# A change to a kernel

A Trainium2 kernel in raw Bass. Each change is traced through the code before it is run; then its result is given, and at the end why.

## The inputs

From the reference program:

~~~python
kernel_name = 'mk_macaron_d1_jaxref_r8_7475c8'
~~~

The reference program's inputs, by name, type and shape:

~~~text
L0_attn_x: float32 [2, 512, 256]
L0_attn_Wq: float32 [256, 128]
L0_attn_Wk: float32 [256, 128]
L0_attn_Wkg1: float32 [256, 16]
L0_attn_Wkg2: float32 [16, 128]
L0_attn_bkg2: float32 [128]
L0_attn_Wv: float32 [256, 256]
L0_attn_Wg: float32 [256, 256]
L0_attn_bg: float32 [256]
L0_attn_Wo: float32 [256, 256]
L0_attn_ln1_w: float32 [256]
L0_attn_ln2_w: float32 [256]
L0_attn_W1: float32 [256, 704]
L0_attn_W3: float32 [256, 704]
L0_attn_W2: float32 [704, 256]
L0_ffn_weight: float32 [256, 256]
L0_ffn_bias: float32 [256]
~~~

## The kernel

This version passes the check below. Parts that the changes do not touch are left out, as marked.

~~~python
from contextlib import ExitStack
import numpy as np
import concourse.bass as bass
from concourse import mybir
F32 = mybir.dt.float32
F32R = mybir.dt.float32r
BF16 = mybir.dt.bfloat16
I32 = mybir.dt.int32
ALU = mybir.AluOpType
ACT = mybir.ActivationFunctionType
AX = mybir.AxisListType
P = 128
B, L, D = 2, 512, 256
KC = D // P
NT = L // P
H = 16
KD = D // 2 // H
HD = D // H
RANK = 16
HID = 704
NH = 6
LAST = HID - (NH - 1) * P
OCT = P // H
QMAX = 127.0
ROUND = 12582912.0
EPS = 1e-5
NORMALIZER = 16.0
KSCALE = float(D // H) ** -0.5
STAGES = 3
VB = 10
AHEAD = 5
PIECES = [("v0", 256), ("v1", 256), ("k", 256), ("q", 256), ("g0", 256), ("g1", 256)]
FULL = HID - LAST
PIECES2 = [("o", 512), ("w1a", FULL), ("w3a", FULL), ("w1b", FULL), ("w3b", FULL), ("wl", 4 * LAST),
           ("w2a", 768), ("w2b", 768)]
PE_FIRST = ("ffn", "xnT", "v", "z", "k", "q", "g", "mean", "var", "wo", "up", "down")
def schedule():
    def pe(*stage):
        return ("pe", *stage)
    def split(*names):
        return [("split", p) for p in names]
    def halves(kind, *where):
        return [(kind, *where, 0), (kind, *where, 1)]
    s = [("consts",), ("quant", 1, 0, 0), ("xqT", 1, 0, 0), ("wquant",), pe("ffn", 1, 0, 0),
         ("quant", 1, 0, 1), ("xqT", 1, 0, 1), pe("ffn", 1, 0, 1), ("small",), *split("v0", "v1", "k"),
         ("ffn", 1, 0, 0), ("reload", 0), ("reload", 1), ("moments", 0, 0), ("ffn", 1, 0, 1), ("moments", 0, 1),
         *split("q", "g0", "g1"),
         ("norm1", 0, 0), ("norm1", 0, 1), ("gatew",),
         pe("xnT", 1, 0, 0), pe("xnT", 1, 0, 1), ("xnT", 1, 0, 0), ("xnT", 1, 0, 1), *split("o", "w1a", "w3a"),
         pe("v", 0, 0), pe("z", 0), pe("k", 0), pe("v", 0, 1), pe("q", 0), pe("g", 0, 0), pe("g", 0, 1),
         ("v", 0, 0), *[("load", 0, d) for d in range(OCT)],
         ("quant", 1, 1, 0), ("z", 0), ("k", 0), ("decay", 0), ("v", 0, 1),
         *[("load", 0, d) for d in range(OCT, VB)], *split("w1b"),
         *[("kv", 0, d) for d in range(AHEAD)],
         ("quant", 1, 1, 1), ("g", 0, 0), ("g", 0, 1),
         ("xqT", 1, 1, 0), pe("ffn", 1, 1, 0), ("xqT", 1, 1, 1), pe("ffn", 1, 1, 1), ("xin", 0, 0), ("xin", 0, 1)]
    def total(b, d):
        s.append(("sum", b, d))
        n = b * HD + d + VB
        if n < 2 * HD:
            s.append(("load", *divmod(n, HD)))
    def scans(b, sides):
        for d in range(HD):
            if d + AHEAD < HD:
                s.append(("kv", b, d + AHEAD))
            s.append(("scan", b, d))
            s.extend(sides[d])
            if d >= LAG:
                total(b, d - LAG)
            if d == OCT + LAG:
                s.append(("ocopy", b, 0))
        for d in range(HD - LAG, HD):
            total(b, d)
        s.append(("ocopy", b, 1))
    scans(0, [
        [],
        [("ffn", 1, 1, 0)],
        [("moments", 1, 0), ("ffn", 1, 1, 1)],
        [("moments", 1, 1)],
        [("norm1", 1, 0), pe("xnT", 1, 1, 0)],
        [("norm1", 1, 1), pe("xnT", 1, 1, 1)],
        [("xnT", 1, 1, 0)],
        [("xnT", 1, 1, 1), pe("v", 1, 0), pe("z", 1)],
        [("v", 1, 0), pe("k", 1), *split("w3b")],
        [("z", 1), pe("v", 1, 1)],
        [("k", 1), ("v", 1, 1), pe("q", 1)],
        [("decay", 1), pe("g", 1, 0)],
        [("g", 1, 0), pe("g", 1, 1)],
        [("g", 1, 1)],
        [],
        [],
    ])
    s.extend(("kv", 1, d) for d in range(AHEAD))
    scans(1, [
        [pe("mean", 0), ("silug", 0)],
        [("mean", 0)],
        [pe("var", 0), ("xin", 1, 0), ("xin", 1, 1)],
        [("var", 0), *split("wl")],
        [],
        [("gate", 0)],
        [pe("wo", 0, 0), pe("wo", 0, 1)],
        [("wo", 0, 0)],
        [("wo", 0, 1), *split("w2a")],
        [("norm2", 0, 0), pe("xnT", 2, 0, 0)],
        [("norm2", 0, 1), pe("xnT", 2, 0, 1)],
        [("xnT", 2, 0, 0), *split("w2b")],
        [("xnT", 2, 0, 1), pe("up", 0, 0)],
        [("up", 0, 0), pe("up", 0, 1)],
        [("up", 0, 1), pe("down", 0, 0), pe("up", 0, 2)],
        [("up", 0, 2), pe("down", 0, 1)],
    ])
    s += [pe("mean", 1), pe("up", 0, 3), ("mean", 1), ("up", 0, 3), pe("var", 1), pe("down", 0, 2), pe("up", 0, 4), ("silug", 1),
          ("up", 0, 4), pe("down", 0, 3), ("var", 1), pe("up", 0, 5), ("up", 0, 5), ("gate", 1), pe("down", 0, 4),
          pe("wo", 1, 0), pe("wo", 1, 1), ("skip", 0, 0), ("skip", 0, 1), pe("down", 0, 5),
          ("wo", 1, 0), ("wo", 1, 1), ("norm2", 1, 0), ("norm2", 1, 1), pe("xnT", 2, 1, 0), pe("xnT", 2, 1, 1),
          ("down", 0, 0), ("quant", 2, 0, 0), ("xqT", 2, 0, 0),
          ("xnT", 2, 1, 0), ("xnT", 2, 1, 1), pe("up", 1, 0), ("up", 1, 0), ("down", 0, 1), pe("ffn", 2, 0, 0),
          pe("up", 1, 1), ("quant", 2, 0, 1), ("xqT", 2, 0, 1), ("up", 1, 1), ("ffn", 2, 0, 0), ("skip", 1, 0), ("skip", 1, 1)]
    for n in range(2, NH):
        s += [pe("down", 1, n - 2), pe("up", 1, n), ("up", 1, n)]
        if n == 2:
            s += [pe("ffn", 2, 0, 1)]
        if n == 3:
            s += [("ffn", 2, 0, 1)]
    s += [pe("down", 1, NH - 2), pe("down", 1, NH - 1),
          ("down", 1, 0), ("quant", 2, 1, 0), ("xqT", 2, 1, 0), ("down", 1, 1), pe("ffn", 2, 1, 0), ("quant", 2, 1, 1), ("xqT", 2, 1, 1),
          ("ffn", 2, 1, 0), pe("ffn", 2, 1, 1), ("ffn", 2, 1, 1)]
    return s
LAG = 2
SCHEDULE = schedule()
def nth(*stage):
    same = [s for s in SCHEDULE if s[0] == stage[0]]
    return same.index(stage) + 1
def bank_plan():
    uses, turn = [], 0
    def take(key, numbers):
        nonlocal turn
        uses.append((key, numbers[turn % len(numbers)]))
        turn += 1
    for s in SCHEDULE:
        if s[0] == "pe":
            s = s[1:]
        elif s[0] in PE_FIRST:
            continue
        kind = s[0]
        after = kind in ("mean", "var", "wo", "up") or kind in ("xqT", "ffn", "xnT") and s[1] == 2
        b = s[2] if kind in ("xqT", "ffn", "xnT") else s[1] if kind in (*PE_FIRST, "decay", "sum") else 0
        free = [[6, 7], [4, 5]][b] if after else [[6, 7, 4, 5], [6, 7]][b]
        if kind == "wquant":
            take(("wqT",), free)
            take(("ws",), free)
        elif kind == "gatew":
            take(("lowT",), free)
            take(("low",), free)
        elif kind in ("xqT", "ffn", "xnT", "v", "k", "mean", "var", "wo", "z", "g"):
            take(s, free)
        elif kind == "decay":
            uses.append((("a", b), (1, 3)[b]))
        elif kind == "q":
            uses.append((s, (0, 2)[b]))
        elif kind == "up":
            if s[2] < NH - 1:
                take(("upa", *s[1:]), free)
                take(("upb", *s[1:]), free)
            else:
                take(("upab", b), free)
        elif kind == "down" and s[2] == 0:
            uses.extend((("x2", b, j), 2 * b + j) for j in range(2))
        elif kind == "sum" and s[2] % OCT == 0:
            uses.append((("o", b, s[2] // OCT), 4 + s[2] // OCT))
    plan, fills, last = {}, [0] * 8, [None] * 8
    for key, number in uses:
        fills[number] += key[0] != "o"
        plan[key] = (number, fills[number], last[number])
        last[number] = key
    return plan
PLAN = bank_plan()
def macaron_block(nc, x, Wq, Wk, Wkg1, Wkg2, bkg2, Wv, Wg, bg, Wo, ln1_w, ln2_w, W1, W3, W2,
                  ffn_weight, ffn_bias, out):
    ctx = ExitStack()
    with ctx:
        def sb(name, shape, dt=F32):
            return ctx.enter_context(nc.sbuf_tensor(name, shape, dt))
        def sem(name):
            return ctx.enter_context(nc.semaphore(name))
        x_in = sb("x_in", [P, NT, D])
        x1 = sb("x1", [P, B, NT, D])
        xin = sb("xin", [P, B, NT, D])
        cen = sb("cen", [P, NT, D])
        nrm = sb("nrm", [P, NT, D])
        xq = sb("xq", [P, NT, D], BF16)
        xqT = sb("xqT", [P, KC, L], BF16)
        xT_hi = sb("xT_hi", [P, KC, L], F32R)
        xT_lo = sb("xT_lo", [P, KC, L], F32R)
# ... lines 195 to 198 left out
        gs = sb("gs", [P, B, 2, L])
        kv = sb("kv", [P, VB, L])
        oc = sb("oc", [P, 2, L])
        osq = sb("osq", [P, 2, L])
# ... lines 203 to 211 left out
        W = {}
# ... lines 213 to 225 left out
        half_bias = sb("half_bias", [P, D])
        kg1 = sb("kg1", [P, KC, RANK])
        kg1T = sb("kg1T", [RANK, KC, P])
        kg2 = sb("kg2", [RANK, P])
        bz = sb("bz", [P, 1])
        bgc = sb("bgc", [P, 2])
        lnw = sb("lnw", [P, 2, KC])
        epsc = sb("epsc", [P, 1])
        wst = sb("wst", [P, 8])
        half_exp = sb("half_exp", [P, 2, 2])
        stats = sb("stats", [P, NT, 6])
        mv = sb("mv", [P, B, NT, 2])
        var = sb("var", [P, B, NT])
        amax = sb("amax", [P, B, NT])
        xs = sb("xs", [P, B, NT])
# ... lines 241 to 246 left out
        bank = [ctx.enter_context(nc.psum_tensor(f"bank{i}", [P, L], F32)) for i in range(8)]
# ... lines 248 to 253 left out
        w_loaded = sem("w_loaded")
        small_loaded = sem("small_loaded")
        bias_loaded = sem("bias_loaded")
        kg_loaded = sem("kg_loaded")
        const_step = sem("const_step")
        wq_ready = sem("wq_ready")
# ... lines 260 to 285 left out
        v_ready = sem("v_ready")
        v_spread = [sem(f"v_spread{i}") for i in range(VB)]
        k_ready = sem("k_ready")
        abs_ready = sem("abs_ready")
# ... lines 290 to 319 left out
        def read_by(key):
# ... lines 321 to 327 left out
            if kind == "low":
                return gw_lo_ready, 1
            if kind == "xqT":
                return xqT_ready, nth(*key)
            if kind == "ffn":
                return ffn_read, nth(*key)
            if kind == "xnT":
                return xT_lo_ready, 2 * nth(*key)
            if kind == "v":
# ... lines 337 to 343 left out
            if kind in ("q", "a"):
                return qs_ready, HD * (b + 1)
            if kind == "o":
                return o_ready, 2 * key[1] + key[2] + 1
            if kind == "mean":
                return oc_ready, 2 * b + 2
            if kind == "var":
                return lnvar_ready, b + 1
            if kind == "wo":
                return res_ready, nth(*key)
            if kind == "upa":
                return silu_ready, nth("up", *key[1:])
            if kind == "upb":
                return hid_ready, nth("up", *key[1:])
            if kind == "upab":
                return hid_ready, nth("up", b, NH - 1)
            if kind == "x2":
                return x2_ready, nth("down", *key[1:])
        def to_fill(eng, key):
            number, _, former = PLAN[key]
            if former:
                eng.wait_ge(*read_by(former))
            return bank[number], filled[number]
        def complete(eng, key):
            number, fills, _ = PLAN[key]
            eng.wait_ge(filled[number], fills)
            return bank[number]
        def former_hid_used(eng, i):
            b, n = divmod(i - 2, NH)
            if n < NH - 1:
                eng.wait_ge(h_lo_ready, (NH - 1) * b + n + 1)
            else:
                eng.wait_ge(last_lo_ready, b + 1)
        def piece_source(name):
            kc = lambda w, a, b: w.rearrange("(k p) n -> p k n", p=P)[:, :, a:b]
            if name in ("v0", "v1", "g0", "g1"):
                w, k = (Wv, Wg)[name[0] == "g"], int(name[1])
                return [(0, w[k * P:k * P + P, :], slice(0, P))]
# ... lines 382 to 385 left out
            if name == "o":
                w = Wo.rearrange("(h d) n -> d h n", d=HD)
                return [(t * D, w[t * OCT:t * OCT + OCT], slice(0, P)) for t in range(2)]
            if name in ("w1a", "w1b"):
                k = "ab".index(name[2])
                return [(0, W1[k * P:k * P + P, 0:FULL], slice(0, P))]
            if name in ("w3a", "w3b"):
                k = "ab".index(name[2])
                return [(0, W3[k * P:k * P + P, 0:FULL], slice(0, P))]
            if name == "wl":
                return [((2 * k + i) * LAST, w[k * P:k * P + P, FULL:HID], slice(0, P))
                        for k in range(KC) for i, w in enumerate((W1, W3))]
            if name == "w2a":
                return [(0, W2[0:3 * P, :].rearrange("(n p) c -> p n c", p=P), slice(0, P))]
            return [(0, W2[3 * P:5 * P, :].rearrange("(n p) c -> p n c", p=P), slice(0, P)),
                    (2 * D, W2[5 * P:HID, :], slice(LAST, P)),
                    (2 * D, W2[5 * P:HID, :], slice(0, LAST))]
        ALLP = PIECES + PIECES2
        COLS = dict(ALLP)
        PIECE_NO = {name: i for i, (name, _) in enumerate(ALLP)}
        def piece_views(name, split, source):
            if name in ("v0", "v1", "g0", "g1"):
                return (split.rearrange("p (d h) -> p d h", h=H), source.rearrange("p (h d) -> p d h", d=HD))
            return split, source
        def piece_dma(eng, name):
            i = PIECE_NO[name]
            slot = i % STAGES
            if i >= STAGES:
                eng.wait_ge(stage_hi, i - STAGES + 1)
                eng.wait_ge(stage_lo, i - STAGES + 1)
            for col, src, parts in piece_source(name):
                dst = stage[parts, slot, col:col + int(np.prod(src.shape)) // (parts.stop - parts.start)]
                if len(src.shape) == 3 and name != "o":
                    dst = dst.rearrange("p (k n) -> p k n", k=src.shape[1])
                eng.dma_start(dst, src).then_inc(staged[slot], 16)
        def staged_count(name):
            i = PIECE_NO[name]
            return 16 * sum(len(piece_source(ALLP[j][0])) for j in range(i % STAGES, i + 1, STAGES))
        block = ctx.enter_context(nc.Block())
        @block.sync
        def _(sync):
# ... lines 427 to 431 left out
            for s in SCHEDULE:
                if s[0] == "split":
                    i = PIECE_NO[s[1]] + STAGES
                    if i < len(ALLP):
                        piece_dma(sync, ALLP[i][0])
                elif s[0] == "reload":
                    j = s[1]
                    sync.wait_ge(centered, j + 1)
                    sync.wait_ge(xb_ready, j + 1)
                    sync.dma_start(x_in[:, 2 * j:2 * j + 2, :],
                                   x[1, j * D:j * D + D, :].rearrange("(i p) c -> p i c", p=P)
                                   ).then_inc(x_loaded[j], 16)
                elif s[0] == "load":
                    _, b, d = s
                    n = b * HD + d
                    t, c = divmod(d, OCT)
                    sync.wait_ge(v_ready, 2 * b + t + 1)
                    if n >= VB:
                        sync.wait_ge(summed, n - VB + 1)
                    src = v_sb[c * H:c * H + H, t, :]
                    sync.dma_start(kv[:, n % VB, :], src.unsqueeze(1).broadcast_to([H, KD, L])
                                   ).then_inc(v_spread[n % VB], 16)
                elif s[0] == "ffn" and s[1] == 2:
                    _, _, b, j = s
                    sync.wait_ge(y_ready, 2 * b + j + 1)
# ... lines 457 to 461 left out
        def _(pool):
# ... lines 463 to 470 left out
            pool.memset(zeros[:, :], 0.0)
            pool.wait_ge(const_step, 6)
            pool.tensor_copy(ident_bf[:, :], ident[:, :]).then_inc(const_step, 1)
            pool.wait_ge(bias_loaded, 16)
            pool.tensor_scalar(half_bias[:, :], half_bias[:, :], 0.5, 0.0, ALU.mult, ALU.add).then_inc(const_step, 1)
            pool.wait_ge(const_step, 8)
            steps = 0
            def step():
                nonlocal steps
                steps += 1
                return steps
            for s in SCHEDULE:
                if s[0] == "split":
                    name = s[1]
                    i, cols = PIECE_NO[name], COLS[name]
                    slot = i % STAGES
                    hi, lo = W[name]
                    pool.wait_ge(staged[slot], staged_count(name))
                    pool.wait_ge(stage_hi, i + 1)
                    out_view, in_view = piece_views(name, lo[:, :], stage[:, slot, 0:cols])
                    hi_view, _ = piece_views(name, hi[:, :], stage[:, slot, 0:cols])
                    pool.tensor_tensor(out_view, in_view, hi_view.bitcast(F32), ALU.subtract).then_inc(stage_lo, 1)
                elif s[0] == "quant":
                    _, st, b, j = s
                    tiles = slice(2 * j, 2 * j + 2)
                    bias = half_bias[:, :].unsqueeze(1).broadcast_to([P, 2, D])
                    if st == 1:
                        pool.wait_ge(x_loaded[j], 16 * (b + 1))
                        pool.tensor_tensor(x1[:, b, tiles, :], x_in[:, tiles, :], bias, ALU.add).then_inc(xb_ready, 1)
                    else:
                        pool.wait_ge(x2_ready, 2 * b + j + 1)
                        pool.tensor_tensor(xin[:, b, tiles, :], x1[:, b, tiles, :], bias, ALU.add
                                           ).then_inc(x2b_ready, 1)
                elif s[0] == "small":
                    pool.dma_start(kg1[:, :, :], Wkg1.rearrange("(k p) n -> p k n", p=P)).then_inc(kg_loaded, 16)
                    pool.dma_start(kg2[:, :], Wkg2).then_inc(kg_loaded, 16)
                    pool.dma_start(bz[:, :], bkg2.unsqueeze(1)).then_inc(small_loaded, 16)
                    for i, w in enumerate((ln1_w, ln2_w)):
                        pool.dma_start(lnw[:, i, :], w.rearrange("(k p) -> p k", p=P), allow_slow_non_contiguous=True
                                       ).then_inc(small_loaded, 16)
                    for t in range(2):
                        pool.dma_start(bgc[:, t:t + 1], bg.rearrange("(h d) -> d h", d=HD)[t * OCT:t * OCT + OCT, :].unsqueeze(2),
                                       allow_slow_non_contiguous=True).then_inc(small_loaded, 16)
                elif s[:2] == ("pe", "ffn"):
                    _, _, st, b, j = s
                    tiles = slice(2 * j, 2 * j + 2)
                    pool.wait_ge(moments_ready, nth(*s[1:]))
                    pool.tensor_scalar(var[:, b, tiles], mv[:, b, tiles, 1], 1.0, EPS, ALU.mult, ALU.add
                                       ).then_inc(pool_step, 1)
                    pool.wait_ge(pool_step, step())
                    pool.tensor_tensor(var[:, b, tiles], var[:, b, tiles], half_exp[:, 0, :], ALU.pow
                                       ).then_inc(pool_step, 1)
                    pool.wait_ge(pool_step, step())
                    pool.tensor_tensor(xs[:, b, tiles], amax[:, b, tiles], var[:, b, tiles], ALU.mult
                                       ).then_inc(pool_step, 1)
                    pool.wait_ge(pool_step, step())
                    pool.tensor_scalar(xs[:, b, tiles], xs[:, b, tiles], 1.0 / QMAX, 1e-12, ALU.mult, ALU.max
                                       ).then_inc(xs_ready, 1)
                elif s[0] == "moments":
                    _, b, j = s
                    tiles = slice(2 * j, 2 * j + 2)
                    pool.wait_ge(nvar_ready, 2 * b + j + 1)
                    pool.tensor_tensor(nrs[:, b, j, :, :], nvar[:, b, j, :, :], half_exp[:, :, :], ALU.pow
                                       ).then_inc(nrs_ready, 1)
                    pool.wait_ge(nrs_ready, 2 * b + j + 1)
                    pool.tensor_tensor(nmr[:, b, tiles], mv[:, b, tiles, 0], nrs[:, b, j, 0, :], ALU.mult
                                       ).then_inc(pool_step, 1)
                    pool.wait_ge(pool_step, step())
                    pool.tensor_scalar(nmr[:, b, tiles], nmr[:, b, tiles], -1.0, 0.0, ALU.mult, ALU.add
                                       ).then_inc(nmr_ready, 1)
                elif s[0] == "kv":
                    _, b, d = s
                    n = b * HD + d
                    pool.wait_ge(k_ready, b + 1)
                    pool.wait_ge(v_spread[n % VB], 16 * (n // VB + 1))
                    pool.tensor_tensor(kv[:, n % VB, :], kv[:, n % VB, :], k_sb[:, b, :], ALU.mult
                                       ).then_inc(kv_ready, 1)
                elif s[0] == "var":
                    b = s[1]
                    pool.wait_ge(g_ready, 2 * b + 2)
                    pool.wait_ge(osq_ready, 2 * b + 2)
                    for t in range(2):
                        pool.tensor_tensor(oc[:, t, :], oc[:, t, :], gs[:, b, t, :], ALU.mult).then_inc(sg_ready, 1)
                elif s[0] == "wo":
                    _, b, j = s
                    tiles = slice(2 * j, 2 * j + 2)
                    pool.wait_ge(ssum_ready, NT * b + 2 * j + 2)
                    pool.tensor_scalar(mrs[:, b, tiles], ssum[:, b, tiles], 1.0 / D, EPS, ALU.mult, ALU.add
                                       ).then_inc(pool_step, 1)
                    pool.wait_ge(pool_step, step())
                    pool.tensor_tensor(mrs[:, b, tiles], mrs[:, b, tiles], half_exp[:, 0, :], ALU.pow
                                       ).then_inc(mrs_ready, 1)
                elif s[0] == "skip":
                    _, b, j = s
                    tiles = slice(2 * j, 2 * j + 2)
                    pool.wait_ge(res_ready, 2 * b + j + 1)
                    pool.tensor_tensor(x1[:, b, tiles, :], x1[:, b, tiles, :], xin[:, b, tiles, :], ALU.add
                                       ).then_inc(skip_ready, 1)
                elif s[0] == "up" and s[2] < NH - 1:
                    _, b, n = s
                    i = b * NH + n
                    pool.wait_ge(h_hi_ready, i + 1)
                    pool.tensor_tensor(h_lo[:, n, :], hid[:, i % 2, :], h_hi[:, n, :].bitcast(F32), ALU.subtract
                                       ).then_inc(h_lo_ready, 1)
        @block.scalar
        def _(act):
            act.dma_start(w_in[:, :, :], ffn_weight.rearrange("(j p) c -> p j c", p=P)).then_inc(w_loaded, 16)
            act.dma_start(half_bias[:, :], ffn_bias.unsqueeze(0).broadcast_to([P, D])).then_inc(bias_loaded, 16)
            steps = 0
            act.preload_act_table_set("natural_log_exp_and_others")
            for s in SCHEDULE:
                if s[0] == "split":
                    name = s[1]
                    i, cols = PIECE_NO[name], COLS[name]
                    slot = i % STAGES
                    act.wait_ge(staged[slot], staged_count(name))
                    out_view, in_view = piece_views(name, W[name][0][:, :], stage[:, slot, 0:cols])
                    act.activation(out_view, in_view, ACT.Copy).then_inc(stage_hi, 1)
                elif s[0] == "wquant":
                    pb = complete(act, ("wqT",))
                    act.activation(wqT[:, :, :].rearrange("p k n -> p (k n)"), pb[:, 0:D].bitcast(BF16),
                                   ACT.Copy).then_inc(wqT_ready, 1)
                    pb = complete(act, ("ws",))
                    act.activation(half_ws[:, :], pb[:, 0:D], ACT.Copy, scale=0.5).then_inc(ws_ready, 1)
                elif s[0] == "gatew":
                    pb = complete(act, ("lowT",))
                    act.activation(kg1T[:, :, :].rearrange("p k n -> p (k n)"), pb[0:RANK, 0:D], ACT.Copy
                                   ).then_inc(kg1T_ready, 1)
                    pb = complete(act, ("low",))
                    act.activation(W["gw"][0][:, :], pb[:, 0:D], ACT.Copy).then_inc(gw_hi_ready, 1)
                elif s[0] == "xqT":
                    _, st, b, j = s
                    n = nth(*s)
                    pb = complete(act, s)
                    if n > 2:
                        complete(act, [q for q in SCHEDULE if q[0] == "ffn"][n - 3])
                    act.activation(xqT[:, :, j * D:j * D + D], pb[:, 0:D].bitcast(BF16).rearrange(
                        "p (k n) -> p k n", k=KC), ACT.Copy).then_inc(xqT_ready, 1)
                elif s[0] == "xin":
                    _, b, j = s
                    act.wait_ge(nmr_ready, 2 * b + j + 1)
                    for c in range(2):
                        i = 2 * j + c
                        act.activation(xin[:, b, i, :], x1[:, b, i, :], ACT.Identity, scale=nrs[:, b, j, 0, c:c + 1],
                                       bias=nmr[:, b, i:i + 1]).then_inc(xin_ready, 1)
                elif s[0] == "xnT":
                    _, st, b, j = s
                    n = nth(*s)
                    pb = complete(act, s)
                    if n == 1:
                        act.wait_ge(small_loaded, 16 * 5)
                    if n > 2 and j == 0:
                        complete(act, [("g", 0, 1), ("g", 1, 1), ("upab", 0)][(n - 1) // 2 - 1])
                    for k in range(KC):
                        act.activation(xT_hi[:, k, j * D:j * D + D], pb[:, k * D:k * D + D], ACT.Identity,
                                       scale=lnw[:, st - 1, k:k + 1]).then_inc(xT_hi_ready, 1)
                elif s[0] == "v":
                    _, b, t = s
                    pb = complete(act, s)
                    if b:
                        act.wait_ge(kv_ready, (t + 1) * OCT)
                    act.activation(v_sb[:, t, :], pb[:, :], ACT.Copy).then_inc(v_ready, 1)
                elif s[0] == "z":
                    b = s[1]
                    pb = complete(act, s)
                    if b:
                        act.wait_ge(gl_ready, 1)
                        act.preload_act_table_set("natural_log_exp_and_others")
                    act.activation(lg[:, :], pb[:, :], ACT.Abs, bias=bz[:, :]).then_inc(abs_ready, 1)
                    act.wait_ge(abs_ready, b + 1)
                    act.activation(lg[:, :], lg[:, :], ACT.Exp, scale=-1.0).then_inc(scalar_step, 1)
                    steps += 1
                    act.wait_ge(scalar_step, steps)
                    act.activation(lg[:, :], lg[:, :], ACT.Ln, bias=1.0).then_inc(ln_ready, 1)
                elif s[0] == "decay":
                    b = s[1]
                    act.wait_ge(gl_ready, b + 1)
# ... lines 648 to 653 left out
                elif s[0] == "g":
                    _, b, t = s
                    pb = complete(act, s)
                    act.activation(gs[:, b, t, :], pb[:, :], ACT.Identity, bias=bgc[:, t:t + 1]
                                   ).then_inc(graw_ready, 1)
                elif s[0] == "silug":
                    b = s[1]
                    act.wait_ge(graw_ready, 2 * b + 2)
                    for t in range(2):
                        act.activation(gs[:, b, t, :], gs[:, b, t, :], ACT.Silu).then_inc(g_ready, 1)
                elif s[0] == "ocopy":
                    _, b, t = s
                    act.wait_ge(summed, b * HD + (t + 1) * OCT)
                    if b:
                        act.wait_ge(oT_lo_ready, 2 * b)
                    act.activation(oc[:, t, :], bank[4 + t][:, :], ACT.Copy).then_inc(o_ready, 1)
                elif s[0] == "mean":
                    b = s[1]
                    for t in range(2):
                        act.wait_ge(oc_ready, 2 * b + t + 1)
                        act.activation(osq[:, t, :], oc[:, t, :], ACT.Square).then_inc(osq_ready, 1)
                elif s[0] == "var":
                    b = s[1]
                    pb = complete(act, s)
# ... lines 678 to 680 left out
                    act.activation(osq[:, 0, :], osq[:, 0, :], ACT.Exp, scale=-0.5).then_inc(orstd_ready, 1)
                elif s[0] == "gate":
                    b = s[1]
                    if b:
                        complete(act, ("wo", b - 1, 1))
                    for t in range(2):
                        act.wait_ge(on_ready, 2 * b + t + 1)
                        act.activation(oT_hi[:, t, :], oc[:, t, :], ACT.Copy).then_inc(oT_hi_ready, 1)
                elif s[0] == "wo":
                    _, b, j = s
                    act.wait_ge(res_ready, 2 * b + j + 1)
                    if b and j == 0:
                        act.wait_ge(ssum_ready, NT)
                    for i in range(2 * j, 2 * j + 2):
                        act.activation(squares[:, i, :], xin[:, b, i, :], ACT.Square,
                                       accum_out=ssum[:, b, i:i + 1]).then_inc(ssum_ready, 1)
                elif s[0] == "up":
                    _, b, n = s
                    i = b * NH + n
                    if i >= 2:
                        act.wait_ge(hid_ready, i - 1)
                    if n < NH - 1:
                        pb = complete(act, ("upa", b, n))
                        act.activation(sil[:, i % 2, :], pb[:, :], ACT.Silu).then_inc(silu_ready, 1)
                        r = slice(0, P)
                    else:
                        pb = complete(act, ("upab", b))
                        r = slice(LAST, P)
                        act.activation(sil[r, i % 2, :], pb[0:LAST, :], ACT.Silu).then_inc(silu_ready, 1)
                    act.wait_ge(hid_ready, i + 1)
                    if b and n == 0:
                        complete(act, ("x2", b - 1, 1))
                    act.activation(h_hi[r, n, :], hid[r, i % 2, :], ACT.Copy).then_inc(h_hi_ready, 1)
        @block.tensor
        def _(pe):
            def product3(dst, lhs, rhs, first, last):
                pe.matmul(dst, lhs[0], rhs[0], start=first, stop=False)
                pe.matmul(dst, lhs[0], rhs[1], start=False, stop=False)
                return pe.matmul(dst, lhs[1], rhs[0], start=False, stop=last)
            def project(key, pieces):
                pb, full = to_fill(pe, key)
                for k in range(KC):
                    mm = product3(pb[:, :], pieces[k], (xT_hi[:, k, :], xT_lo[:, k, :]), k == 0, k == KC - 1)
                mm.then_inc(full, 1)
            def both(name, a, b):
                return (W[name][0][:, a:b], W[name][1][:, a:b])
            pe.wait_ge(const_step, 7)
            for s in SCHEDULE:
                if s[0] == "pe":
                    s = s[1:]
                elif s[0] in PE_FIRST:
                    continue
                if s[0] == "wquant":
                    pe.wait_ge(wq_ready, 1)
                    pb, full = to_fill(pe, ("wqT",))
# ... lines 736 to 742 left out
                    pe.matmul(pb[:, 0:D], ones[:, :], wdiag[:, :, :].rearrange("p j n -> p (j n)"),
                              start=True, stop=True).then_inc(full, 1)
                elif s[0] == "gatew":
                    pe.wait_ge(kg_loaded, 32)
                    pb, full = to_fill(pe, ("lowT",))
                    for k in range(KC):
                        mm = pe.transpose(pb[0:RANK, k * P:k * P + P], kg1[:, k, :], ident[:, :])
                    mm.then_inc(full, 1)
                    pe.wait_ge(kg1T_ready, 1)
                    pb, full = to_fill(pe, ("low",))
                    for k in range(KC):
                        mm = pe.matmul(pb[:, k * P:k * P + P], kg1T[:, k, :], kg2[:, :], start=True, stop=True)
                    mm.then_inc(full, 1)
                elif s[0] == "xqT":
                    _, st, b, j = s
                    pe.wait_ge(xq_ready, nth(*s))
# ... lines 759 to 764 left out
                    mm.then_inc(full, 1)
                elif s[0] == "ffn":
                    _, st, b, j = s
                    pe.wait_ge(xqT_ready, nth("xqT", st, b, j))
                    pe.wait_ge(wqT_ready, 1)
                    pb, full = to_fill(pe, s)
                    for c in range(2):
                        i = 2 * j + c
                        for k in range(KC):
                            mm = pe.matmul(pb[:, c * D:c * D + D], xqT[:, k, i * P:i * P + P], wqT[:, k, :],
                                           start=(k == 0), stop=(k == KC - 1))
                    mm.then_inc(full, 1)
                elif s[0] == "xnT":
                    _, st, b, j = s
                    pe.wait_ge(xn_ready, nth(*s))
# ... lines 780 to 785 left out
                elif s[0] == "v":
                    _, b, t = s
                    if t == 0:
                        pe.wait_ge(xT_lo_ready, 2 * nth("xnT", 1, b, 1))
                    pe.wait_ge(stage_lo, PIECE_NO["v1"] + 1)
                    project(s, [both(f"v{k}", t * P, t * P + P) for k in range(KC)])
                elif s[0] == "z":
# ... lines 793 to 797 left out
                elif s[0] == "g":
                    _, b, t = s
                    pe.wait_ge(stage_lo, PIECE_NO["g1"] + 1)
                    project(s, [both(f"g{k}", t * P, t * P + P) for k in range(KC)])
                elif s[0] == "sum":
                    _, b, d = s
                    n = b * HD + d
                    t, c = divmod(d, OCT)
                    j, par = divmod(c, 2)
# ... lines 807 to 840 left out
                elif s[0] == "up":
                    _, b, n = s
                    if n == 0:
                        pe.wait_ge(xT_lo_ready, 2 * nth("xnT", 2, b, 1))
                        pe.wait_ge(stage_lo, PIECE_NO["w3b"] + 1)
                    if n < NH - 1:
                        project(("upa", b, n), [both("w1" + c, n * P, n * P + P) for c in "ab"])
# ... lines 848 to 880 left out
        def _(dve):
            steps = 0
            def step():
                nonlocal steps
                steps += 1
                return steps
            def moments(src, b, j):
                for c in range(2):
                    ins = dve.bn_stats(stats[:, 2 * j + c, :], src[:, 2 * j + c, :])
                ins.then_inc(vector_step, 1)
                dve.wait_ge(vector_step, step())
                for c in range(2):
                    ins = dve.bn_aggr(mv[:, b, 2 * j + c, :], stats[:, 2 * j + c, :])
                ins.then_inc(vector_step, 1)
                dve.wait_ge(vector_step, step())
            for s in SCHEDULE:
# ... lines 897 to 1017 left out
                elif s[0] == "decay":
# ... lines 1019 to 1022 left out
                    dve.wait_ge(abs_ready, b + 1)
                    dve.tensor_scalar(lm[:, :], pb[:, :], bz[:, :], 0.0, ALU.add, ALU.min).then_inc(min_ready, 1)
                    dve.wait_ge(min_ready, b + 1)
                    dve.wait_ge(ln_ready, b + 1)
                    dve.tensor_tensor(lm[:, :], lm[:, :], lg[:, :], ALU.subtract).then_inc(gl_ready, 1)
                elif s[0] == "scan":
# ... lines 1029 to 1034 left out
                    dve.wait_ge(kv_ready, n + 1)
                    dve.tensor_tensor_scan(slot, decay[:, :], slot, 0.0, ALU.mult, ALU.add).then_inc(scanned, 1)
                    if d:
                        before = kv[:, (n - 1) % VB, :]
# ... lines 1039 to 1095 left out
_INS = ['L0_attn_x', 'L0_attn_Wq', 'L0_attn_Wk', 'L0_attn_Wkg1', 'L0_attn_Wkg2', 'L0_attn_bkg2', 'L0_attn_Wv',
        'L0_attn_Wg', 'L0_attn_bg', 'L0_attn_Wo', 'L0_attn_ln1_w', 'L0_attn_ln2_w', 'L0_attn_W1', 'L0_attn_W3',
        'L0_attn_W2', 'L0_ffn_weight', 'L0_ffn_bias']
def kernel(**inputs):
# ... lines 1100 to 1103 left out
    for name in _INS:
        a = np.ascontiguousarray(inputs[name])
        arrays[name] = a
        args.append(nc.dram_tensor(name, a.shape, mybir.dt.from_np(a.dtype), kind="ExternalInput").ap())
    out = nc.dram_tensor("out", (B, L, D), F32, kind="ExternalOutput").ap()
# ... lines 1109 to 1112 left out
~~~

## The check

Each version is built for the chip and then run in the instruction-level simulator with its race detector on. The run must end, and the outputs must be finite and agree with the reference within bounds. A version can fail by a data race, a semaphore race, a deadlock, NaN or inf, wrong values, a read of memory that it has not written, or a refusal by the build. The simulator fills memory that was never written with NaN and refuses most reads of bytes that still belong to an earlier tile. The race detector takes semaphore waits and drains, with what follows from them, as order. Queue order serves between TensorE's matmuls and transposes, except in the row-tile case below; on another engine it does not order a compute instruction's write after an earlier compute instruction's read, whatever the distance. It also counts as data races, when nothing orders them, two engines on one PSUM bank and 32-partition quadrant, reads included; two matmuls from different row tiles of one tiling mode into one bank and quadrant; and two Pool instructions in which different Q7 cores both read or both write the same 16 partitions, the cores being counted from each operand's start partition. A wait on an engine's compute instruction covers its earlier compute instructions. Most reads of SBUF or PSUM bytes last written under another tensor's name are refused, padding included.

## Change 1, to the kernel above

~~~diff
--- before.py
+++ after.py
@@ -41,18 +41,18 @@
         return [("split", p) for p in names]
     def halves(kind, *where):
         return [(kind, *where, 0), (kind, *where, 1)]
-    s = [("consts",), ("quant", 1, 0, 0), ("xqT", 1, 0, 0), ("wquant",), pe("ffn", 1, 0, 0),
-         ("quant", 1, 0, 1), ("xqT", 1, 0, 1), pe("ffn", 1, 0, 1), ("small",), *split("v0", "v1", "k"),
-         ("ffn", 1, 0, 0), ("reload", 0), ("reload", 1), ("moments", 0, 0), ("ffn", 1, 0, 1), ("moments", 0, 1),
-         *split("q", "g0", "g1"),
-         ("norm1", 0, 0), ("norm1", 0, 1), ("gatew",),
-         pe("xnT", 1, 0, 0), pe("xnT", 1, 0, 1), ("xnT", 1, 0, 0), ("xnT", 1, 0, 1), *split("o", "w1a", "w3a"),
-         pe("v", 0, 0), pe("z", 0), pe("k", 0), pe("v", 0, 1), pe("q", 0), pe("g", 0, 0), pe("g", 0, 1),
+    s = [("consts",), ("quant", 1, 0, 0), ("xqT", 1, 0, 0), ("small",), ("wquant",), pe("ffn", 1, 0, 0),
+         ("quant", 1, 0, 1), ("xqT", 1, 0, 1), pe("ffn", 1, 0, 1), *split("v0", "v1"),
+         ("ffn", 1, 0, 0), ("reload", 0), ("reload", 1), ("moments", 0, 0), *split("k", "q"),
+         ("ffn", 1, 0, 1), ("moments", 0, 1), ("gatew",), *split("g0", "g1", "o"),
+         ("norm1", 0, 0), ("norm1", 0, 1),
+         pe("xnT", 1, 0, 0), pe("xnT", 1, 0, 1), ("xnT", 1, 0, 0), ("xnT", 1, 0, 1), *split("w1a", "w3a"),
+         pe("v", 0, 0), pe("k", 0), pe("z", 0), pe("v", 0, 1), pe("q", 0), pe("g", 0, 0), pe("g", 0, 1),
          ("v", 0, 0), *[("load", 0, d) for d in range(OCT)],
-         ("quant", 1, 1, 0), ("z", 0), ("k", 0), ("decay", 0), ("v", 0, 1),
-         *[("load", 0, d) for d in range(OCT, VB)], *split("w1b"),
+         ("quant", 1, 1, 0), ("quant", 1, 1, 1), ("k", 0), ("z", 0), ("decay", 0), ("v", 0, 1),
+         *[("load", 0, d) for d in range(OCT, VB)],
          *[("kv", 0, d) for d in range(AHEAD)],
-         ("quant", 1, 1, 1), ("g", 0, 0), ("g", 0, 1),
+         ("g", 0, 0), ("g", 0, 1),
          ("xqT", 1, 1, 0), pe("ffn", 1, 1, 0), ("xqT", 1, 1, 1), pe("ffn", 1, 1, 1), ("xin", 0, 0), ("xin", 0, 1)]
     def total(b, d):
         s.append(("sum", b, d))
@@ -73,49 +73,50 @@
             total(b, d)
         s.append(("ocopy", b, 1))
     scans(0, [
-        [],
         [("ffn", 1, 1, 0)],
         [("moments", 1, 0), ("ffn", 1, 1, 1)],
         [("moments", 1, 1)],
-        [("norm1", 1, 0), pe("xnT", 1, 1, 0)],
-        [("norm1", 1, 1), pe("xnT", 1, 1, 1)],
-        [("xnT", 1, 1, 0)],
-        [("xnT", 1, 1, 1), pe("v", 1, 0), pe("z", 1)],
-        [("v", 1, 0), pe("k", 1), *split("w3b")],
-        [("z", 1), pe("v", 1, 1)],
-        [("k", 1), ("v", 1, 1), pe("q", 1)],
-        [("decay", 1), pe("g", 1, 0)],
+        [("norm1", 1, 0), pe("xnT", 1, 1, 0), ("norm1", 1, 1), pe("xnT", 1, 1, 1)],
+        [],
+        [("xnT", 1, 1, 0), ("xnT", 1, 1, 1), pe("v", 1, 0), pe("k", 1)],
+        [("v", 1, 0), pe("z", 1)],
+        [("k", 1), pe("v", 1, 1)],
+        [("z", 1), pe("q", 1)],
+        [("v", 1, 1), pe("g", 1, 0)],
+        [("decay", 1)],
         [("g", 1, 0), pe("g", 1, 1)],
         [("g", 1, 1)],
+        [],
         [],
         [],
     ])
     s.extend(("kv", 1, d) for d in range(AHEAD))
     scans(1, [
-        [pe("mean", 0), ("silug", 0)],
-        [("mean", 0)],
-        [pe("var", 0), ("xin", 1, 0), ("xin", 1, 1)],
-        [("var", 0), *split("wl")],
+        [pe("mean", 0), *split("w1b", "w3b")],
+        [("mean", 0), ("silug", 0), ("silug", 1)],
+        [pe("var", 0)],
+        [("var", 0), ("xin", 1, 0), ("xin", 1, 1)],
         [],
         [("gate", 0)],
-        [pe("wo", 0, 0), pe("wo", 0, 1)],
+        [pe("wo", 0, 0), pe("wo", 0, 1), *split("wl", "w2a")],
         [("wo", 0, 0)],
-        [("wo", 0, 1), *split("w2a")],
+        [("wo", 0, 1), *split("w2b")],
         [("norm2", 0, 0), pe("xnT", 2, 0, 0)],
         [("norm2", 0, 1), pe("xnT", 2, 0, 1)],
-        [("xnT", 2, 0, 0), *split("w2b")],
+        [("xnT", 2, 0, 0)],
         [("xnT", 2, 0, 1), pe("up", 0, 0)],
         [("up", 0, 0), pe("up", 0, 1)],
-        [("up", 0, 1), pe("down", 0, 0), pe("up", 0, 2)],
-        [("up", 0, 2), pe("down", 0, 1)],
+        [("up", 0, 1), pe("up", 0, 2)],
+        [("up", 0, 2), pe("down", 0, 0)],
     ])
-    s += [pe("mean", 1), pe("up", 0, 3), ("mean", 1), ("up", 0, 3), pe("var", 1), pe("down", 0, 2), pe("up", 0, 4), ("silug", 1),
-          ("up", 0, 4), pe("down", 0, 3), ("var", 1), pe("up", 0, 5), ("up", 0, 5), ("gate", 1), pe("down", 0, 4),
-          pe("wo", 1, 0), pe("wo", 1, 1), ("skip", 0, 0), ("skip", 0, 1), pe("down", 0, 5),
-          ("wo", 1, 0), ("wo", 1, 1), ("norm2", 1, 0), ("norm2", 1, 1), pe("xnT", 2, 1, 0), pe("xnT", 2, 1, 1),
-          ("down", 0, 0), ("quant", 2, 0, 0), ("xqT", 2, 0, 0),
-          ("xnT", 2, 1, 0), ("xnT", 2, 1, 1), pe("up", 1, 0), ("up", 1, 0), ("down", 0, 1), pe("ffn", 2, 0, 0),
-          pe("up", 1, 1), ("quant", 2, 0, 1), ("xqT", 2, 0, 1), ("up", 1, 1), ("ffn", 2, 0, 0), ("skip", 1, 0), ("skip", 1, 1)]
+    s += [pe("mean", 1), pe("up", 0, 3), ("mean", 1), ("up", 0, 3), pe("var", 1), pe("down", 0, 1), ("var", 1),
+          pe("up", 0, 4), pe("down", 0, 2), ("gate", 1), pe("down", 0, 3), pe("wo", 1, 0), pe("wo", 1, 1),
+          ("up", 0, 4), pe("up", 0, 5), ("wo", 1, 0), ("wo", 1, 1), pe("down", 0, 4), ("up", 0, 5),
+          ("norm2", 1, 0), ("norm2", 1, 1), pe("xnT", 2, 1, 0), pe("xnT", 2, 1, 1), pe("down", 0, 5),
+          ("skip", 0, 0), ("skip", 0, 1),
+          ("xnT", 2, 1, 0), ("xnT", 2, 1, 1), pe("up", 1, 0), ("down", 0, 0), ("quant", 2, 0, 0), ("xqT", 2, 0, 0),
+          ("up", 1, 0), pe("ffn", 2, 0, 0), pe("up", 1, 1), ("down", 0, 1), ("up", 1, 1), ("quant", 2, 0, 1),
+          ("xqT", 2, 0, 1), ("ffn", 2, 0, 0), ("skip", 1, 0), ("skip", 1, 1)]
     for n in range(2, NH):
         s += [pe("down", 1, n - 2), pe("up", 1, n), ("up", 1, n)]
         if n == 2:
@@ -123,8 +124,8 @@
         if n == 3:
             s += [("ffn", 2, 0, 1)]
     s += [pe("down", 1, NH - 2), pe("down", 1, NH - 1),
-          ("down", 1, 0), ("quant", 2, 1, 0), ("xqT", 2, 1, 0), ("down", 1, 1), pe("ffn", 2, 1, 0), ("quant", 2, 1, 1), ("xqT", 2, 1, 1),
-          ("ffn", 2, 1, 0), pe("ffn", 2, 1, 1), ("ffn", 2, 1, 1)]
+          ("down", 1, 0), ("quant", 2, 1, 0), ("xqT", 2, 1, 0), ("down", 1, 1), pe("ffn", 2, 1, 0), ("quant", 2, 1, 1),
+          ("xqT", 2, 1, 1), ("ffn", 2, 1, 0), pe("ffn", 2, 1, 1), ("ffn", 2, 1, 1)]
     return s
 LAG = 2
 SCHEDULE = schedule()
@@ -145,7 +146,7 @@
         kind = s[0]
         after = kind in ("mean", "var", "wo", "up") or kind in ("xqT", "ffn", "xnT") and s[1] == 2
         b = s[2] if kind in ("xqT", "ffn", "xnT") else s[1] if kind in (*PE_FIRST, "decay", "sum") else 0
-        free = [[6, 7], [4, 5]][b] if after else [[6, 7, 4, 5], [6, 7]][b]
+        free = [4, 5, 6, 7] if kind == "up" and b else [[6, 7], [4, 5]][b] if after else [[6, 7, 4, 5], [6, 7]][b]
         if kind == "wquant":
             take(("wqT",), free)
             take(("ws",), free)
@@ -501,16 +502,6 @@
                         pool.wait_ge(x2_ready, 2 * b + j + 1)
                         pool.tensor_tensor(xin[:, b, tiles, :], x1[:, b, tiles, :], bias, ALU.add
                                            ).then_inc(x2b_ready, 1)
-                elif s[0] == "small":
-                    pool.dma_start(kg1[:, :, :], Wkg1.rearrange("(k p) n -> p k n", p=P)).then_inc(kg_loaded, 16)
-                    pool.dma_start(kg2[:, :], Wkg2).then_inc(kg_loaded, 16)
-                    pool.dma_start(bz[:, :], bkg2.unsqueeze(1)).then_inc(small_loaded, 16)
-                    for i, w in enumerate((ln1_w, ln2_w)):
-                        pool.dma_start(lnw[:, i, :], w.rearrange("(k p) -> p k", p=P), allow_slow_non_contiguous=True
-                                       ).then_inc(small_loaded, 16)
-                    for t in range(2):
-                        pool.dma_start(bgc[:, t:t + 1], bg.rearrange("(h d) -> d h", d=HD)[t * OCT:t * OCT + OCT, :].unsqueeze(2),
-                                       allow_slow_non_contiguous=True).then_inc(small_loaded, 16)
                 elif s[:2] == ("pe", "ffn"):
                     _, _, st, b, j = s
                     tiles = slice(2 * j, 2 * j + 2)
@@ -586,6 +577,16 @@
                     act.wait_ge(staged[slot], staged_count(name))
                     out_view, in_view = piece_views(name, W[name][0][:, :], stage[:, slot, 0:cols])
                     act.activation(out_view, in_view, ACT.Copy).then_inc(stage_hi, 1)
+                elif s[0] == "small":
+                    act.dma_start(kg1[:, :, :], Wkg1.rearrange("(k p) n -> p k n", p=P)).then_inc(kg_loaded, 16)
+                    act.dma_start(kg2[:, :], Wkg2).then_inc(kg_loaded, 16)
+                    act.dma_start(bz[:, :], bkg2.unsqueeze(1)).then_inc(small_loaded, 16)
+                    for i, w in enumerate((ln1_w, ln2_w)):
+                        act.dma_start(lnw[:, i, :], w.rearrange("(k p) -> p k", p=P), allow_slow_non_contiguous=True
+                                       ).then_inc(small_loaded, 16)
+                    for t in range(2):
+                        act.dma_start(bgc[:, t:t + 1], bg.rearrange("(h d) -> d h", d=HD)[t * OCT:t * OCT + OCT, :].unsqueeze(2),
+                                       allow_slow_non_contiguous=True).then_inc(small_loaded, 16)
                 elif s[0] == "wquant":
                     pb = complete(act, ("wqT",))
                     act.activation(wqT[:, :, :].rearrange("p k n -> p (k n)"), pb[:, 0:D].bitcast(BF16),
~~~

### Trace

1. The hunks, in order.
 - Opening schedule: `("small",)` moves ahead of `wquant`. The splits v0 to o and `gatew` are regrouped. `pe("k", 0)` precedes `pe("z", 0)`, and `quant 1 1 1` moves up. `w1b` leaves.
 - Scan sides: batch 1's norm, xnT, v, k, z and decay are regrouped. `w1b`, `w3b`, `wl`, `w2a` and `w2b` are placed later or regrouped. Both `silug` come together. `down 0 n` shifts later.
 - Tail list: `var 1`, `gate 1`, `wo 1` and the `up 0 4/5` entries are reordered. `pe("up", 1, 0)` now stands before `("xqT", 2, 0, 0)`, and `("up", 1, 0)` after it.
 - Loop tail: a line break only.
 - `bank_plan`: `up` of batch 1 takes from `[4, 5, 6, 7]` instead of `[4, 5]`.
 - The `small` DMAs move from Pool to the scalar queue: kg1, kg2, bz, lnw, bgc, with semaphores `kg_loaded` and `small_loaded`.

2. Small loads. Are the waits still full counts? `kg_loaded` gets 2 × 16 and PE waits 32. `small_loaded` gets 1 + 2 + 2 DMAs, and `act.wait_ge(small_loaded, 16 * 5)` asks for 80. Each wait needs every increment, so completion order between the DMAs does not matter. The Trainium skill's DMA page says a plain DMA from ACT is hardware-generated and that only the full count means landed. Closed by those two waits.

3. Piece order. Splits run v0, v1, k, q, g0, g1, o, w1a, w3a, w1b, w3b, wl, w2a, w2b, which equals PIECES + PIECES2. So `stage_hi` reaching `i + 1` still names piece i. First trip: sync at v0 issues q into slot 0 after both counters reach 1. Middle trip: at w1a (7) it issues w3b (10), waiting 8. Last trip: at wl (11) nothing remains after w2b (13), which was issued at w3b (10). The up branch waits `PIECE_NO["w3b"] + 1` = 11, and w3b now splits in the first side of the second scan, well before `pe("up", 0, 0)`. Closed.

4. `gatew` before `norm1`. The scalar engine reaches it after splits k and q. Split q needs the DMA sync issues at v0, which waits on Pool's v0 subtraction, and that precedes `moments 0 0` on Pool. No cycle there.

5. k before z. The last PE reader of `xT_hi` in batch 0 is still `g 0 1`, and in batch 1 `g 1 1`. The list `[("g", 0, 1), ("g", 1, 1), ("upab", 0)]` still guards overwrites. The z and k waits on PE are left out, so nothing rests on them. For `lg`, batch 1's z waits `gl_ready` 1, raised by DVE after it read `lg`.

6. `silug 1` early. It waits `graw_ready` 4, and both batch 1 g stages are in the first scan. It touches `gs[:, 1]`, while Pool's `var 0` reads `gs[:, 0]` after `g_ready` 2. Disjoint.

7. `bank_plan` must be rerun, since `turn` is shared. Takes, with their turn numbers:
 - xqT100 0, wqT 1, ws 2, ffn100 3, xqT101 4, ffn101 5, lowT 6, low 7.
 - xnT100 8, xnT101 9, v00 10, k0 11, z0 12, v01 13, g00 14, g01 15. q and decay use fixed banks and do not turn.
 - xqT110 16, ffn110 17, xqT111 18, ffn111 19, xnT110 20, xnT111 21, v10 22, k1 23, z1 24, v11 25, g10 26, g11 27.
 - mean0 28, var0 29, wo00 30, wo01 31, xnT200 32, xnT201 33, up00 34 and 35, up01 36 and 37, up02 38 and 39.
 - mean1 40, up03 41 and 42, var1 43, up04 44 and 45, wo10 46, wo11 47, upab0 48, xnT210 49, xnT211 50.
 - up10: upa 51, upb 52. Then xqT200 53, ffn200 54.

8. Banks at that place. upa(1,0): `[4, 5, 6, 7][51 % 4]` = index 3 = bank 7. upb(1,0): 52 % 4 = 0, bank 4. xqT(2,0,0): stage 2, batch 0, free `[6, 7]`, 53 % 2 = 1, bank 7. So in `uses` the bank 7 entry just before xqT(2,0,0) is upa(1,0). `last[number]` makes it the `former`.

9. Does the scalar engine release that bank before it needs xqT(2,0,0)? `read_by(("upa", 1, 0))` gives `silu_ready, nth("up", 1, 0)`. Six `up` entries of batch 0 come first, so the value is 7. The seventh increment is `act.activation(sil[:, i % 2, :], pb[:, :], ACT.Silu).then_inc(silu_ready, 1)` in the scalar engine's `("up", 1, 0)` branch. The tail list has `pe("up", 1, 0), ("down", 0, 0), ("quant", 2, 0, 0), ("xqT", 2, 0, 0),` and only then `("up", 1, 0)`. The scalar engine walks SCHEDULE in order, so it meets xqT(2,0,0) first. There it runs `pb = complete(act, s)`, waiting for bank 7's fill by xqT(2,0,0).

10. Who makes that fill? PE, in its `xqT` branch, ending with `mm.then_inc(full, 1)`. Part of that branch is left out, but `full` is what `to_fill` returns, as in every neighbour. `to_fill` does `eng.wait_ge(*read_by(former))`, that is `silu_ready >= 7`. PE waits for the scalar engine's Silu; the scalar engine waits for PE's transpose. The fill of bank 7 by upa(1,0) leaves the count one short of what `complete` asks, so it cannot satisfy it. The cycle has no way out.

11. Was it avoided before? The former order put `("xqT", 2, 0, 0)` before `pe("up", 1, 0)`, and up of batch 1 used only `[4, 5]`, apart from `[6, 7]`. Both properties are gone.

12. Remaining places, briefly. `gate 1` waits for `wo 0 1`, which comes much earlier. `h_hi` reuse in batch 1 is held by `complete(act, ("x2", b - 1, 1))`, and all `down 0` fills stand before `pe("up", 1, 0)`. The batch 1 `xin` writes come before its `wo`. No printed line of these shows an unordered access on the way to the tail.

13. Weighing. The wait cycle over bank 7 follows from fixed program order and fixed counts, so it holds on every schedule. No earlier fault turned up in the printed lines. The forecast is that the run stops with PE and the scalar engine waiting on each other at xqT(2,0,0).

Verdict before the run: it deadlocks (chance of passing: 4 in 100).

### Result

The version deadlocked.

~~~text
DeadlockException: Deadlock detected!
simulate(): machine quiescent with 25 timeline(s) still parked — deadlock:
  core 0 I-1344: parked on SemWait { wait: SyncWait { sync_type: semaphore, id: 182, ant_name: Some("silu_ready"), wait_mode: sem_ge_imm, wait_value: Some(7), wait_reg: None }, receive_overhead_ns: 29 }
  core 0 I-189: parked on SemWait { wait: SyncWait { sync_type: semaphore, id: 189, ant_name: Some("y_ready"), wait_mode: sem_ge_imm, wait_value: Some(1), wait_reg: None }, receive_overhead_ns: 0 }
  core 0 I-2014: parked on SemWait { wait: SyncWait { sync_type: semaphore, id: 182, ant_name: Some("silu_ready"), wait_mode: sem_ge_imm, wait_value: Some(7), wait_reg: None }, receive_overhead_ns: 11 }
  core 0 I-458: parked on SemWait { wait: SyncWait { sync_type: semaphore, id: 184, ant_name: Some("h_hi_ready"), wait_mode: sem_ge_imm, wait_value: Some(7), wait_reg: None }, receive_overhead_ns: 35 }
[cut]
~~~

## Trying a fix

Steps 9 and 10 found it: I-1344 and I-2014 await `silu_ready` 7, I-458 `h_hi_ready` 7; the message is cut. Scalar `("up", 1, 0)` must precede `xqT`. Likewise upb(1,3), take 62, follows ffn(2,0,1), take 60, on bank 6: `("ffn", 2, 0, 1)` must precede `("up", 1, 3)`.

~~~diff
--- before.py
+++ after.py
@@ -115,13 +115,11 @@
           ("norm2", 1, 0), ("norm2", 1, 1), pe("xnT", 2, 1, 0), pe("xnT", 2, 1, 1), pe("down", 0, 5),
           ("skip", 0, 0), ("skip", 0, 1),
-          ("xnT", 2, 1, 0), ("xnT", 2, 1, 1), pe("up", 1, 0), ("down", 0, 0), ("quant", 2, 0, 0), ("xqT", 2, 0, 0),
-          ("up", 1, 0), pe("ffn", 2, 0, 0), pe("up", 1, 1), ("down", 0, 1), ("up", 1, 1), ("quant", 2, 0, 1),
+          ("xnT", 2, 1, 0), ("xnT", 2, 1, 1), pe("up", 1, 0), ("down", 0, 0), ("quant", 2, 0, 0), ("up", 1, 0),
+          ("xqT", 2, 0, 0), pe("ffn", 2, 0, 0), pe("up", 1, 1), ("down", 0, 1), ("up", 1, 1), ("quant", 2, 0, 1),
           ("xqT", 2, 0, 1), ("ffn", 2, 0, 0), ("skip", 1, 0), ("skip", 1, 1)]
     for n in range(2, NH):
         s += [pe("down", 1, n - 2), pe("up", 1, n), ("up", 1, n)]
         if n == 2:
-            s += [pe("ffn", 2, 0, 1)]
-        if n == 3:
-            s += [("ffn", 2, 0, 1)]
+            s += [pe("ffn", 2, 0, 1), ("ffn", 2, 0, 1)]
     s += [pe("down", 1, NH - 2), pe("down", 1, NH - 1),
           ("down", 1, 0), ("quant", 2, 1, 0), ("xqT", 2, 1, 0), ("down", 1, 1), pe("ffn", 2, 1, 0), ("quant", 2, 1, 1),
~~~

Neither move changes PE's order, so every take and fill count stays. Scalar raises `silu_ready` 7 before it waits for the transpose, and the likely vector read of ffn(2,0,1) now precedes the wait for upb(1,3). Recounting the later takes shows no further reader behind its refill. The risk is a race in left-out vector lines, or one that the deadlock hid in the stages after the stop; both seem less likely than a pass. Chance of passing: 82 in 100.

The patched version passed the check.

The pass confirms that the patched version runs to its end with correct outputs; it was not run on a chip. The patch cures the wait cycle and keeps the widened pool. It gives up copying the xqT(2,0,0) transpose ahead of `("up", 1, 0)`. The try's "must precede" is too strong: separate banks would do too. Its second hunk rests partly on left-out vector lines, and no run tested it alone.

## Why change 1 failed

A refill of a bank waits for the former occupant's reader, so that reader has to come, on its own engine, before any wait for the refill. The rule comes from `eng.wait_ge(*read_by(former))` in `to_fill` and the in-order walk of SCHEDULE. Before the change, separate pools and the earlier `("xqT", 2, 0, 0)` protected these lines.

A chip would hang too: the Trainium skill's page on debugging hangs lists unsatisfiable waits as a cause.

The trace in hindsight. The forecast was right. Steps 7 to 10 decided it, and their recount holds. Step 10 rested partly on the left-out part of the tensor engine's `xqT` branch, and said so; the parked wait on `silu_ready` supports it. The trace did not follow the banks past turn 54, so it missed the likely second cycle of upb(1,3) and ffn(2,0,1) on bank 6. The patched version passed with that place mended as well, so no run shows whether it alone would have hung. The pass does settle the doubts about the stages after the stop, as the patched version orders them.

To carry over. When a change lets a rotating PSUM bank pool overlap another stage's pool, or reorders stages sharing one, recompute each affected use's former occupant. Then check that its reader comes before any wait, on the reader's engine, for the new fill, and that nothing the reader waits for on another engine lies behind that fill.
